# A change to a kernel

A Trainium2 kernel in raw Bass. Each change is traced through the code before it is run; then its result is given, and at the end why.

## The inputs

From the reference program:

~~~python
kernel_name = 'mk_vit_tower_d2_tok_img1024_r4_2649e9'
~~~

The reference program's inputs, by name, type and shape:

~~~text
x: float32 [16, 3, 96, 96]
L0_tok_W: float32 [256, 768]
L0_tok_b: float32 [256]
L0_tok_cls_token: float32 [1, 1, 256]
L0_tok_pos_embed: float32 [1, 37, 256]
L0_attn_w_kv_down: float32 [256, 128]
L0_attn_w_kv_up: float32 [128, 2048]
L0_attn_w_q: float32 [256, 1024]
L0_attn_w_out: float32 [1024, 256]
L0_ffn_gate_w: float32 [8, 256]
L0_ffn_w_gate: float32 [8, 1024, 256]
L0_ffn_w_up: float32 [8, 1024, 256]
L0_ffn_w_down: float32 [8, 256, 1024]
L1_attn_ln1_g: float32 [256]
L1_attn_ln1_b: float32 [256]
L1_attn_Wq: float32 [256, 1024]
L1_attn_Wk: float32 [256, 1024]
L1_attn_Wv: float32 [256, 1024]
L1_attn_Wo: float32 [1024, 256]
L1_attn_ln2_g: float32 [256]
L1_attn_ln2_b: float32 [256]
L1_attn_Wf1: float32 [256, 1024]
L1_attn_Wf2: float32 [1024, 256]
L1_ffn_norm_scale: float32 [256]
L1_ffn_w_router: float32 [8, 256]
L1_ffn_w_up: float32 [8, 1024, 256]
L1_ffn_w_down: float32 [8, 256, 512]
~~~

## The kernel

This version passes the check below. Parts that the changes do not touch are left out, as marked.

~~~python
from contextlib import ExitStack
import concourse.bass as bass
from concourse import mybir
ALU = mybir.AluOpType
ACT = mybir.ActivationFunctionType
AXX = mybir.AxisListType.X
F32 = mybir.dt.float32
U32 = mybir.dt.uint32
P = 128
IMAGES, D, SEQ = 16, 256, 37
TOK = IMAGES * SEQ
KD = D // P
NG, TG = IMAGES // 2, 2 * SEQ
GROUPS = [(TG * g, TG) for g in range(NG)]
TILES = [(t, min(P, TOK - t)) for t in range(0, TOK, P)]
NT = len(TILES)
HALF = TOK // 2
PD = 768
KP = PD // P
HEADS, DH = 16, 64
HD = HEADS * DH
KH = HD // P
RANK = 128
HU = 8
UNITS = NG * HEADS // HU
LAG = 3
NPM = LAG + 1
EXPERTS = 8
PICKS = SEQ // EXPERTS * 2
I0 = 1024
K0 = I0 // P
I1 = 512
# ... lines 33 to 38 stand in the diff
W0 = 2 * KD * I0 + K0 * D
W1 = KD * 2 * I1 + K1 * D
BANK = 512
CONST = {}
# ... lines 43 to 49 stand in the diff
GAIN1, BIAS1, GAIN2, BIAS2, NSCALE = range(5)
def column_pieces(t0, n):
    out = []
    if t0 < BANK:
        w = min(n, BANK - t0)
        out.append((lambda m: m, lambda m: t0, 0, w))
    if t0 + n > BANK:
        a = max(t0, BANK)
        out.append((lambda m: 2, lambda m: a - BANK + m * (TOK - BANK), a - t0, t0 + n - a))
    return out
def vit_tower(nc, patches, tok_w, add_a, add_b, w_q, w_kvd, w_kvu, w_out, gate_w, w_e0,
              l1_wq, l1_wk, l1_wv, l1_wo, l1_wf1, l1_wf2, params, router, w_e1, consts, out):
    with ExitStack() as ctx:
        base = (nc.sbuf_base + 31) // 32 * 32
        end = nc.sbuf_usable_end
        def put(name, shape, offset, dt=F32):
            size = 4
            for n in shape[1:]:
                size *= n
            return nc.alloc_sbuf_tensor_at(name, shape, dt, offset=offset), offset + (size + 31) // 32 * 32
        def sem(name):
            return ctx.enter_context(nc.semaphore(name))
        at = base
        cst, at = put("cst", [P, NCONST], at)
        ones, at = put("ones", [P, P], at)
        neg_half, at = put("neg_half", [P, 1], at)
        par, at = put("par", [P, KD, 5], at)
        gw, at = put("gw", [P, KD, EXPERTS], at)
        rw, at = put("rw", [P, KD, EXPERTS], at)
        stat = []
        for n in range(6):
            s_, at = put(f"stat{n}", [P, 8, 12], at)
            stat.append(s_)
        att_small, at = put("att_small", [P, 2, NPM, 3, HU], at)
        rsm, at = put("rsm", [P, 4, 8 * 8], at)
# ... lines 85 to 91 stand in the diff
        h2, r_ = put("h2", [P, NT, D], rows_at)
        z, r_ = put("z", [P, NT, D], r_)
        nrm, r_ = put("nrm", [P, NT, D], r_)
# ... lines 95 to 101 stand in the diff
        v, at = put("v", [P, NG, HD], at)
        pm, at = put("pm", [P, NPM, HU * TG], at)
        pt, at = put("pt", [P, 2, HU * TG], at)
        B_end = at
        b = B
# ... lines 107 to 111 left out
        xin, b = put("xin", [P, KD, EXPERTS * P], b)
        spread, b = put("spread", [P, EXPERTS, TOK], b)
        hid0, b = put("hid0", [P, 3, K0, P], b)
        sg0, b = put("sg0", [P, 2, BANK], b)
        xe, b = put("xe", [P, D], b)
# ... lines 117 to 126 stand in the diff
        xn1, b = put("xn1", [P, NT, D], b)
# ... lines 128 to 134 stand in the diff
        C = at
        wq0, c_ = put("wq0", [P, KD, HD], C)
        wkvd, c_ = put("wkvd", [P, KD, RANK], c_)
        wkvu, c_ = put("wkvu", [P, 2 * HD], c_)
        wout, c_ = put("wout", [P, KH, D], c_)
        wq1, at = put("wq1", [P, KD, HD], C)
        wk1, at = put("wk1", [P, KD, HD], at)
        wv1, at = put("wv1", [P, KD, HD], at)
        wo1, at = put("wo1", [P, KH, D], at)
        at = max(at, c_)
        E = at
        slot0 = []
        for n in range(2):
            s_, at = put(f"slot0_{n}", [P, W0], at)
            slot0.append(s_)
        slot0.append(put("slot0_2", [P, W0], slot2_at)[0])
        E1 = E + W0 * 4
        assert at <= end, (at, end)
        pat, e_ = put("pat", [P, 2, KP, HALF], E1)
        wtok, e_ = put("wtok", [P, KP, D], e_)
# ... lines 155 to 164 stand in the diff
        addp, _ = put("addp", [P, 2, D], B)
        ps = ctx.enter_context(nc.psum_tensor("ps", [P, 8, BANK], F32))
        def const(name, rows=P):
            a, z_ = CONST[name]
            return cst[0:rows, a:z_]
        ident = const("ident")
        d_const, d_par = sem("d_const"), sem("d_par")
# ... lines 172 to 178 stand in the diff
        class Rows:
            def __init__(self, name):
                self.made, self.added = sem(name + "_made"), sem(name + "_added")
                self.var, self.rstd = sem(name + "_var"), sem(name + "_rstd")
                self.var2, self.rstd2 = sem(name + "_var2"), sem(name + "_rstd2")
                self.normed, self.turned, self.xt = sem(name + "_normed"), sem(name + "_turned"), sem(name + "_xt")
        r_tok, r_out0, r_mid, r_out1, r_ffn = [Rows(n) for n in ("tok", "out0", "mid", "out1", "ffn")]
        class Att:
            def __init__(self, name):
                self.made = sem(name + "_proj")
                self.by_act, self.by_dve = sem(name + "_by_act"), sem(name + "_by_dve")
                self.relu = sem(name + "_relu")
                self.scored, self.masked, self.maxed = sem(name + "_scored"), sem(name + "_masked"), sem(name + "_maxed")
                self.shifted, self.expd, self.summed = sem(name + "_shifted"), sem(name + "_expd"), sem(name + "_summed")
                self.p, self.pt_made, self.pt = sem(name + "_p"), sem(name + "_pt_made"), sem(name + "_pt")
                self.y_made, self.y = sem(name + "_y_made"), sem(name + "_y")
        a0, a1 = Att("a0"), Att("a1")
        logits0, shifted0, exped0 = sem("logits0"), sem("shifted0"), sem("exped0")
        apad_set, affinity_made, d_ready, picks_made, onehot_set = (
            sem("apad_set"), sem("affinity_made"), sem("d_ready"), sem("picks_made"), sem("onehot_set"))
        gathered, xin_act, xin_dve, pick_cols, spread_set = (
            sem("gathered"), sem("xin_act"), sem("xin_dve"), sem("pick_cols"), sem("spread_set"))
        gu0, silu0, hid0_set, down0, xe_set, comb0 = (
# ... lines 202 to 216 stand in the diff
            sp.dma_start(addp[0:TG, 1, :], add_b).then_inc(d_add, 16)
            sp.dma_start(cst[:], consts).then_inc(d_const, 16)
            sp.dma_start(pat[:, 1], patches[1]).then_inc(d_pat[1], 16)
            sp.dma_start(wkvd[:], w_kvd).then_inc(d_qkv, 16)
            sp.dma_start(wq0[:], w_q).then_inc(d_qkv, 16)
            sp.dma_start(wkvu[:], w_kvu).then_inc(d_qkv, 16)
            sp.dma_start(wout[:], w_out).then_inc(d_out0, 16)
            sp.dma_start(gw[:], gate_w).then_inc(d_gw, 16)
# ... lines 225 to 230 stand in the diff
            sp.dma_start(slot0[2][:], w_e0[2]).then_inc(d_e0[2], 16)
            for e in range(3, EXPERTS):
                sp.wait_ge(down0, e - 2)
                sp.dma_start(slot0[e % 3][:], w_e0[e]).then_inc(d_e0[e % 3], 16)
                if e == 4:
                    for dst, src in ((wq1, l1_wq), (wk1, l1_wk), (wv1, l1_wv), (wo1, l1_wo)):
                        sp.dma_start(dst[:], src).then_inc(d_l1, 16)
            sp.wait_ge(down0, EXPERTS)
            sp.dma_start(wf1[:], l1_wf1).then_inc(d_ffn, 16)
# ... lines 240 to 253 stand in the diff
        lat = xt_b
        for c in range(2):
            jobs0.append(([(wkvd[:, k, :], half(xt_a, c)[k]) for k in range(KD)],
                          lat[:, 0, c * HALF:(c + 1) * HALF], "copy"))
        for c in range(2):
            for m in range(KH):
# ... lines 260 to 284 left out
        def _(pe):
            def rows(r, tiles, product, src, step_lag=2):
                n = len(tiles)
                for s in range(n + step_lag):
                    if s < n:
                        if s >= 4:
                            pe.wait_ge(r.added, s - 3)
                        product(s, ps[0:tiles[s][1], s % 4, 0:D]).then_inc(r.made, 1)
# ... lines 293 to 298 left out
            def turn(src, size, bank):
                for k in range(KD):
                    last = nc.tensor.transpose(ps[:, bank, k * P:k * P + size], src[:, k * P:(k + 1) * P],
                                               ident[0:size, 0:size])
                return last
# ... lines 304 to 352 left out
            def product_of(lhs, rhs, blocks, tiles):
                def product(s, dst):
                    t0, size = tiles[s]
# ... lines 356 to 361 left out
            def patch_rows(g, dst):
                c, t0 = divmod(GROUPS[g][0], HALF)
# ... lines 364 to 388 left out
            fresh = [True] * 3
            for g, (t0, size) in enumerate(GROUPS):
                for m in range(KD):
                    for bank, col, off, w in column_pieces(t0, size):
                        bk = bank(m)
                        last = nc.tensor.matmul(ps[:, bk, col(m):col(m) + w], h[0:TG, g, m * P:(m + 1) * P],
                                                ident[0:TG, off:off + w], start=fresh[bk], stop=False,
                                                skip_group_check=True)
# ... lines 397 to 411 left out
            for g in range(NG):
                bank = 4 + g % 4
# ... lines 414 to 468 left out
            def h2_rows(s, dst):
                if s == 0:
                    pe.wait_ge(h2t_set, 3)
                t0, size = TILES[s]
# ... lines 473 to 476 left out
            pe.wait_ge(r_mid.xt, NT)
# ... lines 478 to 484 left out
            pe.wait_ge(r_out1.xt, NT)
            pe.wait_ge(d_ffn, 32)
            for j in range(2 * KF):
                c, m = j // KF, j % KF
                if j >= 8:
                    pe.wait_ge(ffn_act, j - 7)
                for k in range(KD):
                    last = nc.tensor.matmul(ps[:, j % 8, 0:HALF], wf1[:, k, m * P:(m + 1) * P],
                                            xt_a[:, k, c * HALF:(c + 1) * HALF], start=(k == 0), stop=(k == KD - 1))
# ... lines 494 to 505 stand in the diff
                for k in range(KD):
# ... lines 507 to 572 stand in the diff
                for i, (t0, size) in enumerate(tiles):
                    act.wait_ge(r.turned, i + 1)
                    src = ps[:, 4 + i % 2, 0:KD * P].rearrange("p (k n) -> p k n", k=KD)[:, :, 0:size]
                    if gain is None:
                        last = nc.scalar.activation(dst[:, :, t0:t0 + size], src, ACT.Copy)
                    for k in range(KD if gain is not None else 0):
                        if bias is None:
                            last = nc.scalar.activation(dst[:, k, t0:t0 + size], src[:, k, :], ACT.Copy,
                                                        scale=par[:, k, gain:gain + 1])
                        else:
                            last = nc.scalar.activation(dst[:, k, t0:t0 + size], src[:, k, :], ACT.Identity,
                                                        scale=par[:, k, gain:gain + 1],
                                                        bias=par[:, k, bias:bias + 1])
                    last.then_inc(r.xt, 1)
            def attention(a, softmax):
                for s in range(UNITS + LAG + 1):
                    u = s - LAG - 1
                    if u >= 0:
                        g, m0 = u * HU // HEADS, u * HU % HEADS // 2
                        act.wait_ge(a.y_made, u + 1)
                        nc.scalar.activation(
                            qt[:, m0:m0 + HU // 2, g * TG:(g + 1) * TG],
                            ps[:, 6, 0:4 * TG].rearrange("p (m n) -> p m n", m=4), ACT.Copy).then_inc(a.y, 1)
# ... lines 596 to 600 left out
                    if 0 <= u < UNITS:
                        act.wait_ge(a.pt_made, u + 1)
                        if u >= 2:
                            act.wait_ge(a.y_made, u - 1)
                        nc.scalar.activation(
# ... lines 606 to 611 stand in the diff
                nc.scalar.activation(dst, job_result(j, dst), ACT.Copy).then_inc(a0.by_act, 1)
            attention(a0, True)
            turned(r_out0, GROUPS, xt_a)
            act.wait_ge(shifted0, 1)
            nc.scalar.activation(rsm[0:TG, 1, :], rsm[0:TG, 0, :], ACT.Exp).then_inc(exped0, 1)
# ... lines 617 to 625 left out
            for half_ in range(2):
                act.wait_ge(gu0, half_ + 1)
                nc.scalar.activation(sg0[:, half_, :], ps[:, 4 + 2 * half_, :], ACT.Silu).then_inc(silu0, 1)
            with act.Fori(1, EXPERTS) as e:
                for half_ in range(2):
                    act.wait_ge(gu0, 2 * e + half_ + 1)
                    act.wait_ge(hid0_set, 2 * e + half_ - 1)
                    nc.scalar.activation(sg0[:, half_, :], ps[:, 4 + 2 * half_, :], ACT.Silu).then_inc(silu0, 1)
            act.wait_ge(comb0, EXPERTS)
            for n in range(2):
                nc.scalar.activation(xt_a[:, n, 0:BANK], ps[:, n, :], ACT.Copy).then_inc(h2t_set, 1)
            nc.scalar.activation(xt_a[:, :, BANK:TOK],
                                 ps[:, 2, 0:2 * (TOK - BANK)].rearrange("p (m n) -> p m n", m=2),
                                 ACT.Copy).then_inc(h2t_set, 1)
            act.wait_ge(d_par, 32)
            turned(r_mid, TILES, xt_b, GAIN1, BIAS1)
            for j in range(len(jobs1)):
                _, dst, kind = jobs1[j]
                if kind == "phi":
                    act.wait_ge(a1.made, j + 1)
                    if j >= 4:
                        act.wait_ge((a1.by_act, a1.by_dve)[j % 2], (j - 4) // 2 + 1)
                    nc.scalar.activation(phi[:, j % 4, 0, :], job_result(j, dst), ACT.Relu,
                                         scale=-1.0).then_inc(a1.relu, 1)
                    act.wait_ge(a1.relu, j + 1)
                    nc.scalar.activation(phi[:, j % 4, 1, :], phi[:, j % 4, 0, :], ACT.Exp,
                                         scale=-1.0).then_inc(a1.expd, 1)
                elif j % 2 == 0:
                    act.wait_ge(a1.made, j + 1)
                    if j == PHI:
                        act.wait_ge(a1.by_act, j // 2)
                    nc.scalar.activation(dst, job_result(j, dst), ACT.Copy).then_inc(a1.by_act, 1)
            attention(a1, False)
            turned(r_out1, TILES, xt_a, GAIN2, BIAS2)
            for j in range(2 * KF):
                c, m = j // KF, j % KF
                act.wait_ge(ffn_made, j + 1)
# ... lines 663 to 688 stand in the diff
            def link(ins):
                steps[0] += 1
                ins.then_inc(dve_step, 1)
                dve.wait_ge(dve_step, steps[0])
            def moments(src, size, s_, o=0, rms=False):
                link(nc.vector.bn_stats(s_[0:size, 0:6], src))
# ... lines 695 to 702 left out
            def rows(r, tiles, dst, addend, normed, s_):
                n = len(tiles)
                for s in range(n + 1):
                    if s < n:
                        size = tiles[s][1]
                        dve.wait_ge(r.made, s + 1)
                        nc.vector.tensor_tensor(dst[0:size, s, :], ps[0:size, s % 4, 0:D], addend(s, size),
                                                ALU.add).then_inc(r.added, 1)
                        dve.wait_ge(r.added, s + 1)
# ... lines 712 to 716 left out
            def attention(a, softmax):
                mask = const("addmask" if softmax else "mulmask", TG)
                for s in range(UNITS + 1):
                    if s < UNITS:
# ... lines 721 to 726 left out
                        for n in range(2):
                            dst = probs3[:, 4 * n:4 * n + 4, :]
                            src = ps[0:TG, 2 * (s % 2) + n, 0:4 * TG].rearrange("p (h t) -> p h t", h=4)
# ... lines 730 to 745 left out
                    if softmax and s >= 1:
                        b = (s - 1) % NPM
                        dve.wait_ge(a.expd, s)
                        link(nc.vector.tensor_reduce(att_small[0:TG, 0, b, 1, :],
                                                     pm[0:TG, b, :].rearrange("p (h t) -> p h t", h=HU), AXX, ALU.add))
# ... lines 751 to 759 stand in the diff
                nc.vector.tensor_copy(dst, job_result(j, dst)).then_inc(a0.by_dve, 1)
            dve.wait_ge(d_const, 16)
            attention(a0, True)
            rows(r_out0, GROUPS, h, lambda s, n: h[0:n, s, :], x, stat[1])
            link(nc.vector.memset(apad[:], 0.0))
# ... lines 765 to 770 left out
            nc.vector.tensor_tensor(r3[0], lg, small.unsqueeze(2).broadcast_to([TG, NG, EXPERTS]),
                                    ALU.subtract).then_inc(shifted0, 1)
# ... lines 773 to 790 left out
            link(nc.vector.tensor_scalar(loc, idf, const("base_local"), None, ALU.add))
            link(nc.vector.tensor_scalar(glo, idf, const("base_global"), None, ALU.add))
# ... lines 793 to 801 left out
            row = const("row", TG)
# ... lines 803 to 842 left out
            for j, (_, dst, kind) in enumerate(jobs1):
                done = (a1.by_act, a1.by_dve)[j % 2]
# ... lines 845 to 848 left out
                elif j % 2 == 1:
                    dve.wait_ge(a1.made, j + 1)
                    nc.vector.tensor_copy(dst, job_result(j, dst)).then_inc(done, 1)
            attention(a1, False)
            rows(r_out1, TILES, z, lambda s, n: z[0:n, s, :], nrm, stat[4])
            for s in range(NT + 2):
                if s < NT:
                    size = TILES[s][1]
                    dve.wait_ge(r_ffn.made, s + 1)
                    nc.vector.tensor_tensor(z[0:size, s, :], ps[0:size, s % 4, 0:D], z[0:size, s, :],
                                            ALU.add).then_inc(r_ffn.added, 1)
                    dve.wait_ge(r_ffn.added, s + 1)
                    link(nc.vector.tensor_tensor(h2[0:size, s, :], z[0:size, s, :], h2[0:size, s, :], ALU.add))
                    moments(h2[0:size, s, :], size, stat[5][:, s, :]).then_inc(r_ffn.var, 1)
                if 1 <= s <= NT:
                    i, size = s - 1, TILES[s - 1][1]
                    dve.wait_ge(r_ffn.rstd, i + 1)
                    link(normalise(w_rows[0:size, i, :], h2[0:size, i, :], size, stat[5][:, i, :]))
                    nc.vector.tensor_tensor(s_sum[0:size, i, :], w_rows[0:size, i, :], h2[0:size, i, :],
                                            ALU.add).then_inc(s_set, 1)
                    moments(w_rows[0:size, i, :], size, stat[0][:, i, :], rms=True).then_inc(r_ffn.var2, 1)
                if s >= 2:
                    i, size = s - 2, TILES[s - 2][1]
                    dve.wait_ge(r_ffn.rstd2, i + 1)
                    nc.vector.tensor_scalar(xn1[0:size, i, :], w_rows[0:size, i, :], stat[0][0:size, i, 9:10],
                                            None, ALU.mult).then_inc(r_ffn.normed, 1)
            sc = g_rows[:, 1, :]
            link(nc.vector.memset(sc, 0.0))
            dve.wait_ge(logits1, 1)
# ... lines 878 to 882 left out
            for i in range(NT):
                last = nc.vector.max(tops[:, i, :], sc3[:, i, :])
            link(last)
            for i in range(NT):
                last = nc.vector.max_index(idx_u[:, i, :], tops[:, i, :], sc3[:, i, :])
# ... lines 888 to 929 stand in the diff
            pool.wait_ge(consts_set, 2)
            def roots(var, rstd, tiles, s_):
                for i, (_, size) in enumerate(tiles):
                    root(i, size, var, rstd, s_)
            def root(i, size, var, rstd, s_):
# ... lines 935 to 937 left out
            def attention(a, softmax):
                shape = [TG, HU, TG]
                for s in range(UNITS + 2):
                    if s >= 2:
# ... lines 942 to 944 left out
                        nc.gpsimd.tensor_tensor(p3, p3, att_small[0:TG, 0 if softmax else 1, b, 2, :].unsqueeze(2)
                                                .broadcast_to(shape), ALU.mult).then_inc(a.p, 1)
                    if softmax and s < UNITS:
                        p3 = pm[0:TG, s % NPM, :].rearrange("p (h t) -> p h t", h=HU)
                        pool.wait_ge(a.maxed, s + 1)
                        nc.gpsimd.tensor_tensor(p3, p3, att_small[0:TG, 0, s % NPM, 0, :].unsqueeze(2)
                                                .broadcast_to(shape), ALU.subtract).then_inc(a.shifted, 1)
# ... lines 952 to 955 left out
            for e in range(EXPERTS):
                nc.gpsimd.tensor_scalar(spread[:, e, :], const("tokens"), picks[:, 4, e:e + 1], None,
                                        ALU.is_equal).then_inc(spread_set, 1)
            def two(r, s_a, s_b):
                for s in range(NT + 1):
                    if s < NT:
                        root(s, TILES[s][1], r.var, r.rstd, s_a)
                    if s >= 1:
                        root(s - 1, TILES[s - 1][1], r.var2, r.rstd2, s_b)
            two(r_mid, stat[2], stat[3])
# ... lines 966 to 985 stand in the diff
    p = np.arange(P)
    def put(name, value):
        a, b = CONST[name]
        c[0:value.shape[0], a:b] = value
    t = np.arange(TG)
# ... lines 991 to 994 left out
    put("same_image", p[:, None] // EXPERTS == np.arange(IMAGES)[None, :])
    put("same_expert", p[:, None] % EXPERTS == np.arange(EXPERTS)[None, :])
    put("fold", t[:, None] % SEQ == np.arange(SEQ)[None, :])
    put("which", t[:, None] // SEQ == np.arange(2)[None, :])
    put("row", p[:, None])
# ... lines 1000 to 1005 stand in the diff
    import numpy as np
    import concourse.bacc as _bacc
    from concourse import mybir as _mybir
    from concourse.bass_utils import run_bass_kernel_spmd as _run
    a = {k: np.asarray(v) for k, v in inputs.items()}
    f = np.float32
    def blocks(w):
# ... lines 1013 to 1019 left out
    cls, pos = a["L0_tok_cls_token"][0], a["L0_tok_pos_embed"][0]
# ... lines 1021 to 1024 left out
    E = EXPERTS
# ... lines 1026 to 1034 left out
    arrays = {
# ... lines 1036 to 1039 left out
        "l1_wq": blocks(a["L1_attn_Wq"]), "l1_wk": blocks(a["L1_attn_Wk"]), "l1_wv": blocks(a["L1_attn_Wv"]),
        "l1_wo": blocks(a["L1_attn_Wo"]), "l1_wf1": blocks(a["L1_attn_Wf1"]), "l1_wf2": blocks(a["L1_attn_Wf2"]),
        "params": blocks(params), "router": blocks(a["L1_ffn_w_router"].T), "w_e1": e1,
        "consts": _constants(),
    }
    arrays = {k: np.ascontiguousarray(v) for k, v in arrays.items()}
# ... lines 1046 to 1053 stand in the diff
~~~

## The check

Each version is built for the chip and then run in the instruction-level simulator with its race detector on. The run must end, and the outputs must be finite and agree with the reference within bounds. A version can fail by a data race, a semaphore race, a deadlock, NaN or inf, wrong values, a read of memory that it has not written, or a refusal by the build. The simulator fills memory that was never written with NaN and refuses most reads of bytes that still belong to an earlier tile.

## Change 1, to the kernel above

~~~diff
--- before.py
+++ after.py
@@ -33,6 +33,7 @@
 K1 = I1 // P
 DF = 1024
 KF = DF // P
+BLOCKS = (2 * TOK + EXPERTS * (P - 1)) // P
 EPS_LN, EPS_RMS, EPS_DEN = 1e-5, 1e-6, 1e-6
 SCALE = DH ** -0.5
 MASKED = -1e30
@@ -43,7 +44,8 @@
 _at = 0
 for _name, _width in [("ident", P), ("addmask", TG), ("mulmask", TG), ("same_image", IMAGES),
                       ("same_expert", EXPERTS), ("fold", SEQ), ("which", 2), ("row", 1),
-                      ("base_local", 1), ("base_global", 1), ("tokens", TOK), ("experts", EXPERTS)]:
+                      ("base_local", 1), ("base_global", 1), ("tokens", TOK), ("experts", EXPERTS),
+                      ("before", P)]:
     CONST[_name] = (_at, _at + _width)
     _at += _width
 NCONST = _at
@@ -85,7 +87,6 @@
         idx_u, at = put("idx_u", [P, NT, 8], at, U32)
         picks, at = put("picks", [P, 6, NT * 8], at)
         g_rows, at = put("g_rows", [P, 4, NT * 8], at)
-        gt, at = put("gt", [P, TOK], at)
         rows_at = at
         h, at = put("h", [P, NG, D], at)
         x, at = put("x", [P, NG, D], at)
@@ -95,7 +96,9 @@
         assert r_ <= at
         xt_a, at = put("xt_a", [P, KD, TOK], at)
         xt_b, at = put("xt_b", [P, KD, TOK], at)
-        st, at = put("st", [P, KD, TOK], at)
+        rank, at = put("rank", [P, 6, NT * EXPERTS], at)
+        pos, at = put("pos", [P, 2, NT], at, U32)
+        bounds, at = put("bounds", [P, 2, EXPERTS], at, mybir.dt.int32)
         B = at
         qt, at = put("qt", [P, KH, TOK], at)
         kt, at = put("kt", [P, KH, TOK], at)
@@ -117,10 +120,13 @@
         slot2_at = b
         assert b + W0 * 4 <= B_end, (b + W0 * 4, B_end)
         b = B
-        gbc, b = put("gbc", [P, EXPERTS, TOK], b)
-        hid1, b = put("hid1", [P, 2, K1, TOK], b)
-        sg1, b = put("sg1", [P, 4, HALF], b)
-        ug1, b = put("ug1", [P, 4, HALF], b)
+        xblk, b = put("xblk", [P, D], B + 32 * 1024)
+        xbt, b = put("xbt", [P, KD, P], b)
+        hid1, b = put("hid1", [P, K1, P], b)
+        sg1, b = put("sg1", [P, 2, 2 * P], b)
+        yblk, b = put("yblk", [P, D], b)
+        picked, b = put("picked", [P, 2, NT, D], b)
+        orow, b = put("orow", [P, NT, D], b)
         assert b <= B + 64 * 1024
         b = B + 64 * 1024
         s_sum, b = put("s_sum", [P, NT, D], b)
@@ -128,7 +134,7 @@
         w_rows, b = put("w_rows", [P, NT, D], b)
         assert b <= B_end
         ft, b = put("ft", [P, KF, TOK], B)
-        oute, b = put("oute", [P, KD, TOK], b)
+        zeros, _ = put("zeros", [P, BLOCKS + 2, D], B + KH * TOK * 2 * 4)
         phi, b = put("phi", [P, 4, 2, HALF], B + (KH * TOK * 2 + NG * HD) * 4)
         assert b <= B_end
         at = B_end
@@ -155,10 +161,10 @@
         assert e_ <= at
         slot1 = []
         e_ = E
-        for n in range(2):
+        for n in range(4):
             s_, e_ = put(f"slot1_{n}", [P, W1], e_)
             slot1.append(s_)
-        assert e_ <= E1
+        assert e_ <= at and E + 2 * W1 * 4 == E1
         wf1, e_ = put("wf1", [P, KD, DF], E1)
         wf2, e_ = put("wf2", [P, KF, D], e_)
         assert e_ <= at
@@ -172,7 +178,7 @@
         d_add, d_tok, d_qkv, d_out0, d_gw = sem("d_add"), sem("d_tok"), sem("d_qkv"), sem("d_out0"), sem("d_gw")
         d_pat = [sem("d_pat_0"), sem("d_pat_1")]
         d_e0 = [sem(f"d_e0_{n}") for n in range(3)]
-        d_e1 = [sem("d_e1_0"), sem("d_e1_1")]
+        d_e1 = [sem(f"d_e1_{n}") for n in range(4)]
         d_l1, d_ffn, d_final = sem("d_l1"), sem("d_ffn"), sem("d_final")
         consts_set = sem("consts_set")
         dve_step = sem("dve_step")
@@ -202,15 +208,27 @@
             sem("gu0"), sem("silu0"), sem("hid0_set"), sem("down0"), sem("xe_set"), sem("comb0"))
         h2t_set = sem("h2t_set")
         ffn_made, ffn_act = sem("hidden_made"), sem("hidden_act")
-        s_set, s_turned, st_set = sem("s_set"), sem("s_turned"), sem("st_set")
-        logits1, logits_out, diff1, exped1, gates_set, gt_made, gt_set = (
-            sem("logits1"), sem("logits_out"), sem("diff1"), sem("exped1"), sem("gates_set"), sem("gt_made"), sem("gt_set"))
-        gbc_made, gbc_set = sem("gbc_made"), sem("gbc_set")
-        gu1, silu1, ug_set, hid1_set, down1 = sem("gu1"), sem("silu1"), sem("ug_set"), sem("hid1_set"), sem("down1")
-        out_set = sem("out_set")
+        s_set, zeros_set, d_zeroed = sem("s_set"), sem("zeros_set"), sem("d_zeroed")
+        logits1, diff1, exped1, chosen_set, ranked, bounds_set = (
+            sem("logits1"), sem("diff1"), sem("exped1"), sem("chosen_set"), sem("ranked"), sem("bounds_set"))
+        d_sorted, d_xblk, x_turned, xbt_set = sem("d_sorted"), sem("d_xblk"), sem("x_turned"), sem("xbt_set")
+        gu1, silu1, hid1_set, down1, y_set, d_y, pos_set, out_set = (
+            sem("gu1"), sem("silu1"), sem("hid1_set"), sem("down1"), sem("y_set"), sem("d_y"), sem("pos_set"),
+            sem("out_set"))
+        stored = sem("stored")
+        d_picked = [sem("d_picked_0"), sem("d_picked_1")]
+        xs = nc.dram_tensor("xs", ((BLOCKS + 2) * P, D), F32, kind="Internal").ap()
+        ys = nc.dram_tensor("ys", (BLOCKS * P, D), F32, kind="Internal").ap()
         block = ctx.enter_context(nc.Block())
         @block.sync
         def _(sp):
+            def store_blocks(e, e_last):
+                first = sp.value_load(bounds[0:1, 0, e:e + 1], min_val=0, max_val=BLOCKS)
+                last = sp.value_load(bounds[0:1, 1, e_last:e_last + 1], min_val=1, max_val=BLOCKS)
+                with sp.Fori(first, last) as b:
+                    sp.wait_ge(y_set, b + 2)
+                    sp.dma_start(ys[bass.ds(b * P, P), :], yblk[:]).then_inc(d_y, 16)
+                return last
             sp.dma_start(pat[:, 0], patches[0]).then_inc(d_pat[0], 16)
             sp.dma_start(wtok[:], tok_w).then_inc(d_tok, 16)
             sp.dma_start(addp[0:TG, 0, :], add_a).then_inc(d_add, 16)
@@ -225,6 +243,8 @@
             sp.dma_start(rw[:], router).then_inc(d_par, 16)
             sp.dma_start(par[:], params).then_inc(d_par, 16)
             sp.dma_start(slot0[0][:], w_e0[0]).then_inc(d_e0[0], 16)
+            sp.wait_ge(zeros_set, 1)
+            sp.dma_start(xs.rearrange("(n p) d -> p n d", p=P), zeros[:]).then_inc(d_zeroed, 16)
             sp.wait_ge(r_tok.made, NG)
             sp.dma_start(slot0[1][:], w_e0[1]).then_inc(d_e0[1], 16)
             sp.wait_ge(r_out0.made, NG)
@@ -240,14 +260,20 @@
             sp.dma_start(wf2[:], l1_wf2).then_inc(d_ffn, 16)
             for n in range(2):
                 sp.dma_start(slot1[n][:], w_e1[n]).then_inc(d_e1[n], 16)
-            with sp.Fori(0, EXPERTS // 2 - 1) as i:
-                for n in range(2):
-                    sp.wait_ge(down1, 2 * i + n + 1)
-                    src = w_e1[bass.ds(2 * i + n + 2, 1)].rearrange("e p w -> (e p) w")
-                    sp.dma_start(slot1[n][:], src).then_inc(d_e1[n], 16)
-            sp.wait_ge(out_set, 3)
-            sp.dma_start(out.rearrange("(k p) t -> p k t", p=P), oute[:]).then_inc(d_final, 16)
-            sp.wait_ge(d_final, 16)
+            sp.wait_ge(r_ffn.made, NT)
+            for n in range(2, 4):
+                sp.dma_start(slot1[n][:], w_e1[n]).then_inc(d_e1[n], 16)
+            sp.wait_ge(bounds_set, 1)
+            for n in range(4):
+                store_blocks(n, n)
+                sp.dma_start(slot1[n][:], w_e1[n + 4]).then_inc(d_e1[n], 16)
+            blocks_end = store_blocks(4, EXPERTS - 1)
+            sp.wait_ge(d_y, 16 * blocks_end + 16)
+            sp.sem_inc(stored, 1)
+            for i in range(NT - 1):
+                sp.wait_ge(out_set, i + 1)
+                sp.dma_start(out[i * P:(i + 1) * P, :], orow[:, i, :]).then_inc(d_final, 16)
+            sp.wait_ge(d_final, 16 * NT)
         def half(src, c):
             return [src[:, k, c * HALF:(c + 1) * HALF] for k in range(KD)]
         jobs0 = []
@@ -494,12 +520,6 @@
                 last.then_inc(ffn_made, 1)
             pe.wait_ge(ffn_act, 2 * KF)
             rows(r_ffn, TILES, product_of(ft, wf2, KF, TILES), xn1)
-            pe.wait_ge(r_ffn.added, NT)
-            for i, (t0, size) in enumerate(TILES):
-                pe.wait_ge(s_set, i + 1)
-                if i == 4:
-                    pe.wait_ge(st_set, 1)
-                turn(s_sum[0:size, i, :], size, i % 4).then_inc(s_turned, 1)
             pe.wait_ge(r_ffn.xt, NT)
             pe.wait_ge(d_par, 32)
             for i, (t0, size) in enumerate(TILES):
@@ -507,66 +527,48 @@
                     last = nc.tensor.matmul(ps[0:size, 6, i * EXPERTS:(i + 1) * EXPERTS], xt_b[:, k, t0:t0 + size],
                                             rw[:, k, :], start=(k == 0), stop=(k == KD - 1))
             last.then_inc(logits1, 1)
-            def gate_up1(n, e, c, m, i=None):
-                j = c * K1 + m
-                if e is None or 8 * e + j >= 2:
-                    pe.wait_ge(ug_set, 8 * (e if e is not None else i) + j - 1)
-                    pe.wait_ge(silu1, 8 * (e if e is not None else i) + j - 1)
-                for w in range(2):
-                    for k in range(KD):
-                        a = k * 2 * I1 + w * I1 + m * P
-                        last = nc.tensor.matmul(ps[:, 4 + 2 * (j % 2) + w, 0:HALF], slot1[n][:, a:a + P],
-                                                xt_b[:, k, c * HALF:(c + 1) * HALF],
-                                                start=(k == 0), stop=(k == KD - 1))
-                last.then_inc(gu1, 1)
-            def down_product1(n, done, first=False):
-                pe.wait_ge(hid1_set, 8 * done)
-                fresh = [first] * 3
-                for m in range(KD):
-                    for k in range(K1):
-                        a = KD * 2 * I1 + k * D + m * P
-                        for bank, col, off, w in column_pieces(0, TOK):
-                            last = nc.tensor.matmul(ps[:, bank(m), col(m):col(m) + w], slot1[n][:, a:a + P],
-                                                    hid1[:, n, k, off:off + w], start=fresh[bank(m)], stop=False,
-                                                    skip_group_check=True)
-                            fresh[bank(m)] = False
-                last.then_inc(down1, 1)
-            pe.wait_ge(gates_set, 1)
-            for i, (t0, size) in enumerate(TILES):
-                last = nc.tensor.transpose(ps[0:EXPERTS, 6 + i // 4, t0 % BANK:t0 % BANK + size],
-                                           g_rows[0:size, 0, i * EXPERTS:(i + 1) * EXPERTS], ident[0:size, 0:size])
-            last.then_inc(gt_made, 1)
-            pe.wait_ge(gt_set, 2)
-            pe.wait_ge(st_set, NT)
-            for e in range(EXPERTS):
-                if e >= 2:
-                    pe.wait_ge(gbc_set, e - 1)
-                sel = ident[0:EXPERTS, e:e + 1].broadcast_to([EXPERTS, P])
-                for c in range(2):
-                    last = nc.tensor.matmul(ps[:, 2 * (e % 2) + c, 0:HALF], sel,
-                                            gt[0:EXPERTS, c * HALF:(c + 1) * HALF], start=True, stop=True)
-                last.then_inc(gbc_made, 1)
-            pe.wait_ge(gbc_set, EXPERTS)
-            blocks = [(c, m) for c in range(2) for m in range(K1)]
-            pe.wait_ge(d_e1[0], 16)
-            for c, m in blocks:
-                gate_up1(0, 0, c, m)
-            pe.wait_ge(d_e1[1], 16)
-            for c, m in blocks[0:4]:
-                gate_up1(1, 1, c, m)
-            down_product1(0, 1, first=True)
-            for c, m in blocks[4:8]:
-                gate_up1(1, 1, c, m)
-            with pe.Fori(1, EXPERTS // 2) as i:
-                for n in range(2):
-                    e = 2 * i + n
-                    pe.wait_ge(d_e1[n], 16 * i + 16)
-                    for c, m in blocks[0:4]:
-                        gate_up1(n, None, c, m, e)
-                    down_product1(1 - n, e)
-                    for c, m in blocks[4:8]:
-                        gate_up1(n, None, c, m, e)
-            down_product1(1, EXPERTS)
+            pe.wait_ge(chosen_set, 1)
+            for i in range(NT):
+                for f in range(i + 1):
+                    k = TILES[f][1]
+                    last = nc.tensor.matmul(ps[:, 4, i * EXPERTS:(i + 1) * EXPERTS],
+                                            (const("before") if f == i else ones)[0:k, :],
+                                            rank[0:k, 2, f * EXPERTS:(f + 1) * EXPERTS], start=(f == 0), stop=(f == i))
+            for f in range(NT):
+                k = TILES[f][1]
+                last = nc.tensor.matmul(ps[:, 5, 0:EXPERTS], ones[0:k, :], rank[0:k, 2, f * EXPERTS:(f + 1) * EXPERTS],
+                                        start=(f == 0), stop=(f == NT - 1))
+            last.then_inc(ranked, 1)
+            def turn_block(landed):
+                pe.wait_ge(d_xblk, landed)
+                turn(xblk, P, 2).then_inc(x_turned, 1)
+            pe.wait_ge(bounds_set, 1)
+            turn_block(16)
+            with pe.Fori(0, EXPERTS // 4) as i:
+                for n in range(4):
+                    first = pe.value_load(bounds[0:1, 0, bass.ds(4 * i + n, 1)], min_val=0, max_val=BLOCKS)
+                    end = pe.value_load(bounds[0:1, 1, bass.ds(4 * i + n, 1)], min_val=1, max_val=BLOCKS)
+                    with pe.Fori(first, end) as b:
+                        pe.wait_ge(d_e1[n], 16 * i + 16)
+                        pe.wait_ge(xbt_set, b + 1)
+                        for half_ in range(2):
+                            for w in range(2):
+                                for m in range(2):
+                                    for k in range(KD):
+                                        a = k * 2 * I1 + w * I1 + (2 * half_ + m) * P
+                                        last = nc.tensor.matmul(ps[:, 4 + 2 * half_ + w, m * P:(m + 1) * P],
+                                                                slot1[n][:, a:a + P], xbt[:, k, :],
+                                                                start=(k == 0), stop=(k == KD - 1))
+                            last.then_inc(gu1, 1)
+                        turn_block(16 * b + 32)
+                        pe.wait_ge(y_set, b + 1)
+                        for k in range(K1):
+                            if k % 2 == 0:
+                                pe.wait_ge(hid1_set, 2 * b + 1 + k // 2)
+                            a = KD * 2 * I1 + k * D
+                            last = nc.tensor.matmul(ps[:, 0, 0:D], hid1[:, k, :], slot1[n][:, a:a + D],
+                                                    start=(k == 0), stop=(k == K1 - 1))
+                        last.then_inc(down1, 1)
         @block.scalar
         def _(act):
             def turned(r, tiles, dst, gain=None, bias=None):
@@ -606,6 +608,7 @@
                             pt[0:TG, u % 2, :].rearrange("p (b n) -> p b n", b=2),
                             ps[0:TG, 4:6, 0:4 * TG], ACT.Copy).then_inc(a.pt, 1)
             turned(r_tok, GROUPS, xt_a)
+            act.wait_ge(d_zeroed, 16)
             for j in range(0, len(jobs0), 2):
                 act.wait_ge(a0.made, j + 1)
                 dst = jobs0[j][1]
@@ -663,26 +666,34 @@
                 nc.scalar.activation(ft[:, m, c * HALF:(c + 1) * HALF], ps[:, j % 8, 0:HALF],
                                      ACT.Gelu).then_inc(ffn_act, 1)
             turned(r_ffn, TILES, xt_b, NSCALE)
-            for i, (t0, size) in enumerate(TILES):
-                act.wait_ge(s_turned, i + 1)
-                src = ps[:, i % 4, 0:KD * P].rearrange("p (k n) -> p k n", k=KD)[:, :, 0:size]
-                nc.scalar.activation(st[:, :, t0:t0 + size], src, ACT.Copy).then_inc(st_set, 1)
             act.wait_ge(diff1, 1)
             nc.scalar.activation(picks[:, 3, 0:NT], picks[:, 2, 0:NT], ACT.Exp).then_inc(exped1, 1)
-            for e in range(EXPERTS):
-                act.wait_ge(gbc_made, e + 1)
-                nc.scalar.activation(gbc[:, e, :].rearrange("p (c n) -> p c n", c=2),
-                                     ps[:, 2 * (e % 2):2 * (e % 2) + 2, 0:HALF], ACT.Copy).then_inc(gbc_set, 1)
-            def silus1(i, first):
-                for j in range(8):
-                    act.wait_ge(gu1, 8 * i + j + 1)
-                    if not first or j >= 4:
-                        act.wait_ge(hid1_set, 8 * i + j - 3)
-                    nc.scalar.activation(sg1[:, j % 4, :], ps[:, 5 + 2 * (j % 2), 0:HALF],
-                                         ACT.Silu).then_inc(silu1, 1)
-            silus1(0, True)
-            with act.Fori(1, EXPERTS) as i:
-                silus1(i, False)
+            def load_block(row):
+                src = xs[bass.ds(row, P), :] if not isinstance(row, int) else xs[row:row + P, :]
+                act.dma_start(xblk[:], src).then_inc(d_xblk, 16)
+            def scaled_block():
+                for k in range(KD):
+                    last = nc.scalar.activation(xbt[:, k, :], ps[:, 2, k * P:(k + 1) * P], ACT.Copy,
+                                                scale=par[:, k, NSCALE:NSCALE + 1])
+                last.then_inc(xbt_set, 1)
+            act.wait_ge(bounds_set, 1)
+            act.wait_ge(d_sorted, 32 * NT)
+            load_block(0)
+            act.wait_ge(x_turned, 1)
+            scaled_block()
+            load_block(P)
+            blocks_end = act.value_load(bounds[0:1, 1, EXPERTS - 1:EXPERTS], min_val=1, max_val=BLOCKS)
+            with act.Fori(0, blocks_end) as b:
+                for half_ in range(2):
+                    act.wait_ge(gu1, 2 * b + half_ + 1)
+                    nc.scalar.activation(sg1[:, half_, :], ps[:, 5 + 2 * half_, 0:2 * P], ACT.Silu).then_inc(silu1, 1)
+                act.wait_ge(x_turned, b + 2)
+                scaled_block()
+                load_block((b + 2) * P)
+            act.wait_ge(d_xblk, 16 * blocks_end + 32)
+            full = (NT - 1) * P
+            act.wait_ge(out_set, NT)
+            act.dma_start(out[full:TOK, :], orow[0:TOK - full, NT - 1, :]).then_inc(d_final, 16)
         @block.vector
         def _(dve):
             steps = [0]
@@ -751,9 +762,11 @@
                         nc.vector.reciprocal(att_small[0:TG, 0, b, 2, :], att_small[0:TG, 0, b, 1, :])\
                             .then_inc(a.summed, 1)
             nc.vector.memset(ones[:], 1.0).then_inc(consts_set, 1)
+            nc.vector.memset(zeros[:], 0.0).then_inc(zeros_set, 1)
             dve.wait_ge(d_add, 32)
             link(nc.vector.tensor_tensor(addp[0:TG, 0, :], addp[0:TG, 0, :], addp[0:TG, 1, :], ALU.add))
             rows(r_tok, GROUPS, h, lambda s, n: addp[0:TG, 0, :], x, stat[0])
+            dve.wait_ge(d_zeroed, 16)
             for j in range(1, len(jobs0), 2):
                 dve.wait_ge(a0.made, j + 1)
                 dst = jobs0[j][1]
@@ -888,42 +901,57 @@
             link(last)
             idf1 = picks[:, 1, :].rearrange("p (i n) -> p i n", i=NT)
             link(nc.vector.tensor_copy(idf1, idx_u[:]))
+            shape = [P, NT, EXPERTS]
+            rk = [rank[:, n, :].rearrange("p (i n) -> p i n", i=NT) for n in range(6)]
+            for n in range(2):
+                last = nc.vector.tensor_tensor(rk[n], const("experts").unsqueeze(1).broadcast_to(shape),
+                                               idf1[:, :, n:n + 1].broadcast_to(shape), ALU.is_equal)
+            link(last)
+            nc.vector.tensor_tensor(rk[2], rk[0], rk[1], ALU.add).then_inc(chosen_set, 1)
             nc.vector.tensor_tensor(picks[:, 2, 0:NT], tops[:, :, 1], tops[:, :, 0], ALU.subtract).then_inc(diff1, 1)
+            dve.wait_ge(ranked, 1)
+            count, used, last_block, first_block, base_row = [g_rows[:, n, 0:EXPERTS] for n in range(4)] + [
+                g_rows[:, 0, EXPERTS:2 * EXPERTS]]
+            link(nc.vector.tensor_copy(count, ps[:, 5, 0:EXPERTS]))
+            link(nc.vector.memset(used, 1.0))
+            for full in range(P, TOK, P):
+                link(nc.vector.scalar_tensor_tensor(used, count, float(full), used, ALU.is_gt, ALU.add))
+            link(nc.vector.tensor_tensor_scan(last_block, ones[:, 0:EXPERTS], used, 0.0, ALU.mult, ALU.add))
+            link(nc.vector.tensor_tensor(first_block, last_block, used, ALU.subtract))
+            nc.vector.tensor_copy(bounds[:, 0, :], first_block)
+            nc.vector.tensor_copy(bounds[:, 1, :], last_block).then_inc(bounds_set, 1)
+            link(nc.vector.tensor_scalar(base_row, first_block, float(P), None, ALU.mult))
+            link(nc.vector.tensor_tensor(rk[3], ps[:, 4, 0:NT * EXPERTS].rearrange("p (i n) -> p i n", i=NT),
+                                         base_row.unsqueeze(1).broadcast_to(shape), ALU.add))
+            for n in range(2):
+                link(nc.vector.tensor_tensor(rk[4], rk[3], rk[n], ALU.mult))
+                link(nc.vector.tensor_reduce(picks[:, 4, n * NT:(n + 1) * NT], rk[4], AXX, ALU.add))
+            nc.vector.tensor_copy(pos[:].rearrange("p n i -> p (n i)"), picks[:, 4, 0:2 * NT]).then_inc(pos_set, 1)
             dve.wait_ge(exped1, 1)
-            link(nc.vector.tensor_scalar(picks[:, 4, 0:NT], picks[:, 3, 0:NT], 1.0, None, ALU.add))
-            link(nc.vector.reciprocal(picks[:, 5, 0:NT], picks[:, 4, 0:NT]))
-            link(nc.vector.tensor_tensor(picks[:, 5, 8:8 + NT], picks[:, 5, 0:NT], picks[:, 3, 0:NT], ALU.mult))
-            shape = [P, NT, EXPERTS]
-            ge = [g_rows[:, n, :].rearrange("p (i n) -> p i n", i=NT) for n in range(4)]
-            for n in range(2):
-                link(nc.vector.tensor_tensor(ge[2 + n], const("experts").unsqueeze(1).broadcast_to(shape),
-                                             idf1[:, :, n:n + 1].broadcast_to(shape), ALU.is_equal))
-                weight = picks[:, 5, 8 * n:8 * n + NT].unsqueeze(2).broadcast_to(shape)
-                link(nc.vector.tensor_tensor(ge[2 + n], ge[2 + n], weight, ALU.mult))
-            nc.vector.tensor_tensor(ge[0], ge[2], ge[3], ALU.add).then_inc(gates_set, 1)
-            dve.wait_ge(gt_made, 1)
-            nc.vector.tensor_copy(gt[0:EXPERTS, 0:BANK], ps[0:EXPERTS, 6, 0:BANK]).then_inc(gt_set, 1)
-            nc.vector.tensor_copy(gt[0:EXPERTS, BANK:TOK], ps[0:EXPERTS, 7, 0:TOK - BANK]).then_inc(gt_set, 1)
-            dve.wait_ge(gbc_set, EXPERTS)
-            def gated_up(i, first):
-                for j in range(8):
-                    c = j // K1
-                    dve.wait_ge(gu1, 8 * i + j + 1)
-                    if not first or j >= 4:
-                        dve.wait_ge(hid1_set, 8 * i + j - 3)
-                    nc.vector.tensor_tensor(ug1[:, j % 4, :], ps[:, 4 + 2 * (j % 2), 0:HALF],
-                                            gbc[:].rearrange("p e t -> p (e t)")[:, bass.ds(i * TOK + c * HALF, HALF)],
-                                            ALU.mult).then_inc(ug_set, 1)
-            gated_up(0, True)
-            with dve.Fori(1, EXPERTS) as i:
-                gated_up(i, False)
-            dve.wait_ge(down1, EXPERTS)
-            for m in range(KD):
-                nc.vector.tensor_tensor(oute[:, m, 0:BANK], ps[:, m, :], st[:, m, 0:BANK], ALU.add)\
-                    .then_inc(out_set, 1)
-            nc.vector.tensor_tensor(oute[:, :, BANK:TOK],
-                                    ps[:, 2, 0:2 * (TOK - BANK)].rearrange("p (m n) -> p m n", m=2),
-                                    st[:, :, BANK:TOK], ALU.add).then_inc(out_set, 1)
+            link(nc.vector.tensor_scalar(picks[:, 0, 0:NT], picks[:, 3, 0:NT], 1.0, None, ALU.add))
+            link(nc.vector.reciprocal(picks[:, 5, 0:NT], picks[:, 0, 0:NT]))
+            link(nc.vector.tensor_tensor(picks[:, 5, NT:2 * NT], picks[:, 5, 0:NT], picks[:, 3, 0:NT], ALU.mult))
+            dve.sem_inc(y_set, 1)
+            blocks_end = dve.value_load(bounds[0:1, 1, EXPERTS - 1:EXPERTS], min_val=1, max_val=BLOCKS)
+            with dve.Fori(0, blocks_end) as b:
+                for half_ in range(2):
+                    dve.wait_ge(silu1, 2 * b + half_ + 1)
+                    nc.vector.tensor_tensor(hid1[:, 2 * half_:2 * half_ + 2, :].rearrange("p k t -> p (k t)"),
+                                            sg1[:, half_, :], ps[:, 4 + 2 * half_, 0:2 * P], ALU.mult)\
+                        .then_inc(hid1_set, 1)
+                dve.wait_ge(down1, b + 1)
+                dve.wait_ge(d_y, 16 * b + 16)
+                nc.vector.tensor_copy(yblk[:], ps[:, 0, 0:D]).then_inc(y_set, 1)
+            dve.wait_ge(s_set, NT)
+            for i, (_, size) in enumerate(TILES):
+                for n in range(2):
+                    dve.wait_ge(d_picked[n], 16 * (i + 1))
+                    last = nc.vector.scalar_tensor_tensor(
+                        orow[0:size, i, :] if n else s_sum[0:size, i, :], picked[0:size, n, i, :],
+                        picks[0:size, 5, n * NT + i:n * NT + i + 1], s_sum[0:size, i, :], ALU.mult, ALU.add)
+                    if n == 0:
+                        link(last)
+                last.then_inc(out_set, 1)
         @block.gpsimd
         def _(pool):
             nc.gpsimd.memset(neg_half[:], -0.5).then_inc(consts_set, 1)
@@ -966,20 +994,21 @@
             attention(a1, False)
             roots(r_out1.var, r_out1.rstd, TILES, stat[4])
             two(r_ffn, stat[5], stat[0])
-            def hidden1(i, n, first=False):
-                for j in range(8):
-                    c, m = j // K1, j % K1
-                    pool.wait_ge(silu1, 8 * i + j + 1)
-                    pool.wait_ge(ug_set, 8 * i + j + 1)
-                    if not first:
-                        pool.wait_ge(down1, i - 1)
-                    nc.gpsimd.tensor_tensor(hid1[:, n, m, c * HALF:(c + 1) * HALF], ug1[:, j % 4, :],
-                                            sg1[:, j % 4, :], ALU.mult).then_inc(hid1_set, 1)
-            hidden1(0, 0, True)
-            hidden1(1, 1, True)
-            with pool.Fori(1, EXPERTS // 2) as i:
+            pool.wait_ge(d_zeroed, 16)
+            pool.wait_ge(pos_set, 1)
+            for i, (_, size) in enumerate(TILES):
                 for n in range(2):
-                    hidden1(2 * i + n, n)
+                    nc.gpsimd.indirect_dma_start(
+                        out=xs, out_offset=bass.IndirectOffsetOnAxis(ap=pos[0:size, n, i:i + 1], axis=0),
+                        in_=xn1[0:size, i, :], in_offset=None).then_inc(d_sorted, 16)
+            pool.sem_inc(d_y, 16)
+            pool.wait_ge(stored, 1)
+            for i, (_, size) in enumerate(TILES):
+                for n in range(2):
+                    nc.gpsimd.indirect_dma_start(
+                        out=picked[0:size, n, i, :], out_offset=None, in_=ys,
+                        in_offset=bass.IndirectOffsetOnAxis(ap=pos[0:size, n, i:i + 1], axis=0))\
+                        .then_inc(d_picked[n], 16)
 def _constants():
     import numpy as np
     c = np.zeros((P, NCONST), np.float32)
@@ -1000,6 +1029,7 @@
     put("base_local", SEQ * (p[:, None] // EXPERTS % 2))
     put("base_global", SEQ * (p[:, None] // EXPERTS))
     put("tokens", np.broadcast_to(np.arange(TOK)[None, :], (P, TOK)))
+    put("before", p[:, None] < p[None, :])
     put("experts", np.broadcast_to(np.arange(EXPERTS)[None, :], (P, EXPERTS)))
     return c
 def kernel(**inputs):
@@ -1046,8 +1076,7 @@
     nc = _bacc.Bacc("TRN2", target_bir_lowering=False, num_devices=1)
     args = [nc.dram_tensor(k, v.shape, _mybir.dt.from_np(v.dtype), kind="ExternalInput").ap()
             for k, v in arrays.items()]
-    args.append(nc.dram_tensor("out_t", (D, TOK), F32, kind="ExternalOutput").ap())
+    args.append(nc.dram_tensor("out_rows", (TOK, D), F32, kind="ExternalOutput").ap())
     vit_tower(nc, *args)
     r = _run(nc, [arrays], core_ids=[0])
-    got = r.results[0]["out_t"]
-    return np.ascontiguousarray(got.reshape(D, IMAGES, SEQ).transpose(1, 2, 0))
+    return np.ascontiguousarray(r.results[0]["out_rows"].reshape(IMAGES, SEQ, D))
~~~

### Trace

1. Diff in order.
 - BLOCKS and a `before` constant.
 - `gt`, `st` go. `rank`, `pos` (U32) and `bounds` (int32) arrive.
 - Region B gets `xblk`, `xbt`, `hid1`, `sg1`, `yblk`, `picked`, `orow`. `zeros` lies at B + KH*TOK*8.
 - `slot1` grows to four slots.
 - New semaphores and DRAM tensors `xs`, `ys`.
 - SP: zeroing DMA, weight reloads, block stores, output stores.
 - PE: residual turns removed; rank matmuls in banks 4 and 5; block loop in banks 0, 2, 4-7.
 - ACT: block loads, scaling, SiLU, last store.
 - DVE: memset, ranks, bounds, positions, block loop, combine.
 - Pool: ten scatters, `sem_inc(d_y, 16)`, ten gathers.
 - Host: output is row-major [592, 256].

2. Is BLOCKS enough? (1184 + 1016) // 128 = 17. `used` starts at 1 and gains one for count above 128, 256, 384 and 512. With k empty experts the bound is (2200 + k) / 128, still 17 for k up to 6. The last prefetch, b = 16, reads rows 18*128 to 19*128, the end of `xs` with 19 blocks. This closes.

3. Space in B. qt and kt take 18944 bytes each, so `zeros` starts at 37888, where `v` starts. It needs 19*256*4 = 19456 bytes against v's 32768. `xblk` starts at 32768; 1024+1024+2048+2048+1024+10240+5120 = 22528, ending at 55296, below 65536. W1 = 3072 words, so 2*W1*4 = 24576 = W0*4, and four slots end exactly at `at`.

4. Are the aliases ordered? `zeros` is read by DMA into `xs`. ACT and DVE each run `wait_ge(d_zeroed, 16)` before jobs0 writes qt/kt/v. Slots 2 and 3 overlay wf1/wf2, loaded after `sp.wait_ge(r_ffn.made, NT)`, when PE has finished both products. Pool waits d_zeroed before scattering.

5. The removed `pe.wait_ge(r_ffn.added, NT)` guarded banks 0-3. `pe.wait_ge(r_ffn.xt, NT)` remains, and xt follows turned, normed and added for all five tiles. Banks 4 and 5 are free by that wait too.

6. Ranks. `before[p, m] = p < m` used as lhsT gives out[m] = sum over p < m; `ones` adds earlier tiles. Tile 4 contracts over 80 rows. Each group finishes before the next `start` in its bank. The scan gives cumulative `last_block`; subtracting `used` gives the first. The two picks of a token lie in different experts, so scatter rows are unique.

7. Bank 4 is read into rk[3] after bounds_set. Can the first gate product overwrite it? PE needs xbt_set 1, hence x_turned 1, hence d_xblk 16, hence ACT's `wait_ge(d_sorted, 32 * NT)`, hence pos_set, which follows the rk[3] read. Closed.

8. Block loop, b = 0. ACT loads block 0, PE turns it in bank 2, ACT scales it (xbt_set 1) and loads block 1. PE forms both halves (gu1 1, 2), waits d_xblk 32 and turns block 1 after xbt_set 1 freed bank 2. y_set is 1 from `dve.sem_inc`. hid1_set 1, 2 release the down product; down1 = 1. DVE waits d_y 16, which Pool supplied, copies yblk and makes y_set 2; SP waits 2 and stores.
 b = 1 needs d_y 32, Pool's 16 plus the completed first store.
 At b = 16 ACT waits x_turned 18, PE waits d_xblk 288, DVE waits d_y 272. Each exists.

9. Reuse in the loop. xbt is rewritten after gu1 2b+2. sg1 is rewritten after the next gu1, which PE issues after hid1_set 2b+2. hid1 is rewritten after down1 b+1. yblk is rewritten after its store. Only one block load and one store are in flight, so a full count means that transfer has landed.

10. Weight slots. `store_blocks(n, n)` waits y_set for expert n's last block, which follows down1. Then `slot1[n]` is reloaded; PE's i = 1 wait is 32 on that slot's own semaphore. Every expert has at least one block. The reload closes.

11. d_y holds 16 before its first DMA. The Trainium skill's DMA page says a DMA semaphore must be 0 at first DMA use. The values still count out, but that rule is broken on the page; whether the simulator objects is not shown.

12. Scatters. Ten DMAs share d_sorted, and ACT waits 160, the complete total; no partial value is trusted. d_final is likewise waited at 80 = 4*16 from SP plus 16 from ACT.

13. Gathers. Pool runs, with nothing between them, `indirect_dma_start(out=picked[0:size, n, i, :] ...).then_inc(d_picked[n], 16)` for i = 0..4. DVE runs `dve.wait_ge(d_picked[n], 16 * (i + 1))`. Is a wait of 16 met only by gather i = 0? Five gathers on d_picked[0] can be in flight; Pool waits only for `stored` before them all. The Trainium skill's DMA page says the sixteen engines finish independently and that two in-flight DMAs sharing a semaphore can fill an earlier DMA's count. Engines 0-14 may post one for i = 0 while engine 0 posts another for i = 1: the count is 16 with engine 15's rows missing. Splitting by n separates only the two picks, not the five tiles.

14. Does another line close step 13? DVE has already left its block loop; `s_set` concerns its own writes. No Pool wait sits between gathers. At i = 4 the wait is 80, the total, and is exact; i = 0 to 3 are ambiguous. Elsewhere the printed code uses totals (d_par 32, d_ffn 32, d_add 32) or separate semaphores (d_pat, d_e0), so this partial wait has a different form.

15. The combine itself: weights at picks[:, 5, n*NT+i], s_sum updated in place and linked, then orow. Values agree with the former gated sum plus residual. Stores wait out_set i+1, met in DVE order.

16. The loop protocol and arithmetic hold. The weak place is the partial waits on d_picked, which increments of different gathers can meet; a race detector reports that even when values come out right. The d_y preload is a lesser doubt. The forecast is a semaphore race, with room for a model that treats gathers on one Pool queue as completing in order.

Verdict before the run: it fails with a semaphore race (chance of passing: 42 in 100).

### Result

The version failed with a semaphore race.

~~~text
SemaphoreRace: DVE (I-4404) waits for semaphore $240 d_picked_0 >= 16, which can be met by Pool (I-4655) (incremented it to 16) and also by Pool (I-4679) (incremented it to 80): on hardware the wait may pass after either.
~~~

## Trying a fix

Step 13 found it. I-4404 is the DVE wait for 16 on `d_picked_0`; I-4655 and I-4679 are two of the five Pool gathers sharing it, reaching 16 and 80. The repair waits for the complete 80, on both semaphores, needing no new ones.

~~~diff
--- before.py
+++ after.py
@@ -946,5 +946,5 @@
             for i, (_, size) in enumerate(TILES):
                 for n in range(2):
-                    dve.wait_ge(d_picked[n], 16 * (i + 1))
+                    dve.wait_ge(d_picked[n], 16 * NT)
                     last = nc.vector.scalar_tensor_tensor(
                         orow[0:size, i, :] if n else s_sum[0:size, i, :], picked[0:size, n, i, :],
~~~

Each `d_picked[n]` receives five increments of 16, so 80 is reachable and needs every gather; all five are issued after `stored` and none waits for DVE, so no cycle arises. No memory or semaphore is added. `d_sorted` and `d_final` already use totals, while `d_y` and `d_xblk` keep one transfer in flight. The remaining risk is a fault hidden behind this one, such as the `d_y` preload or wrong values in the combine. Chance of passing: 88 in 100.

The patched version passed the check.

The pass confirms that waiting for the full 80 removes the race, and that the `d_y` preload and the combine pass this check; the patched version was not run on a chip. It cures the fault with more order than needed: tile 0 gives up its overlap with later gathers. "none waits for DVE" holds only for the combine: `stored` follows stores behind `sp.wait_ge(y_set, b + 2)`, and DVE's block loop raises `y_set`.

## Why change 1 failed

With equal DMA increments such as these, a wait for a count below the total is safe only if each increment it leaves out is ordered after the wait or after the increments it counts. Pool issues the five gathers on each `d_picked[n]` with no wait between them, so for i = 0 to 3 the increments of later gathers are ordered after neither. Before the change no gather fed the output: the residual stayed on chip and `dve.wait_ge(down1, EXPERTS)` guarded the output add. The Trainium skill's DMA page says that the engine completions of a later DMA on a shared semaphore can fill the count of an earlier one, so a chip could let DVE read rows of `picked` that have not landed; no run shows that.

The trace in hindsight. The forecast of a semaphore race was right, and step 13 decided it. Step 14 rightly found that only the i = 4 wait, 80, is exact.

Step 14 has one false remark: "Elsewhere the printed code uses totals" or separate semaphores. `d_xblk` is waited at `16 * b + 32`, `d_y` at `16 * b + 16` and `d_e1[n]` at `16 * i + 16`, all running counts. For the first two, step 9 gives what protects them: one transfer in flight. For `d_e1[n]` it is the order in step 10.

The doubt in step 11 about the `d_y` preload of 16 remains in the patched version, which passed, so this check tolerates it; the chip question stays open. Step 16's allowance for in-order Pool gathers is ruled out by the message.

To carry over. When a change issues several DMAs back to back on one semaphore, check every wait below their total: it is sound if every increment it leaves out is ordered after the wait or after the increments it counts. Otherwise add such an order, give each DMA its own semaphore, or wait for the full total.
